# A change to a kernel

A Trainium2 kernel in raw Bass. Each change is traced through the code before it is run; then its result is given, and at the end why.

## The inputs

From the reference program:

~~~python
kernel_name = 'mk_perceiver_d1_seqx_r4_95a5ed'
~~~

The reference program's inputs, by name, type and shape:

~~~text
x: float32 [32, 64, 256]
ctx_1024: float32 [32, 256, 256]
L0_attn_W_in: float32 [256, 4256]
L0_attn_conv_w: float32 [2176, 1, 4]
L0_attn_conv_b: float32 [2176]
L0_attn_A_log: float32 [32]
L0_attn_D_param: float32 [32]
L0_attn_dt_bias: float32 [32]
L0_attn_norm_w: float32 [2048]
L0_attn_W_out: float32 [2048, 256]
L0_ffn_gate_W: float32 [256, 8]
L0_ffn_W1: float32 [8, 256, 128]
L0_ffn_b1: float32 [8, 128]
L0_ffn_W2: float32 [8, 128, 256]
L0_ffn_b2: float32 [8, 256]
L0_ffn_Ws1: float32 [256, 128]
L0_ffn_bs1: float32 [128]
L0_ffn_Ws2: float32 [128, 256]
L0_ffn_bs2: float32 [256]
L0_ffn_route_scale: float32 []
~~~

## The kernel

This version passes the check below. Parts that the changes do not touch are left out, as marked.

~~~python
from contextlib import ExitStack
import concourse.bass as bass
from concourse import mybir
F32 = mybir.dt.float32
F16 = mybir.dt.float16
ALU = mybir.AluOpType
ACT = mybir.ActivationFunctionType
AX_X = mybir.AxisListType.X
P = 128
NB, T, D = 32, 64, 256
S = 256
KC = D // P
NT = NB * T // P
PAIR = P // T
# ... lines 15 to 22 left out
GT = 4
NG = NT // GT
GB = GT * PAIR
GN = GT * P
HEADS, HD, NS, TAPS = 32, 64, 64, 4
INNER = HEADS * HD
CT = INNER // P
# ... lines 30 to 36 stand in the diff
def perceiver(nc, x, ctx_rows, W_in, conv_w, conv_b, A_log, D_param, dt_bias, norm_w, W_out,
              gate_W, W1, b1, W2, b2, Ws1, bs1, Ws2, bs2, route_scale, out):
    x_rows = x.rearrange("b t d -> (b t) d").rearrange("(n p) d -> p n d", p=P)
    out_rows = out.rearrange("b t d -> (b t) d").rearrange("(n p) d -> p n d", p=P)
    ctx_tiles = ctx_rows.rearrange("b (h p) d -> p b h d", p=P)
    dist = nc.dram_tensor("distances", (NB, T, S), F32, kind="Internal").ap()
    dist_rows = dist.rearrange("b j i -> (b j) i")
    with ExitStack() as ctx:
# ... lines 45 to 48 left out
        bank = [ctx.enter_context(nc.psum_tensor(f"bank{i}", [P, 512], F32)) for i in range(8)]
        p_x, p_z, p_t, p_s, p_y0, p_y1, p_o0, p_o1 = bank
        ident = sb("ident", [P, P])
# ... lines 52 to 58 left out
        row_id = sb("row_id", [P, KC])
# ... lines 60 to 62 left out
        w_in = sb("w_in", [P, KC, PROJ])
        w_out = sb("w_out", [P, CT, D])
        b_1 = sb("b_1", [P, E + 1])
        b_2 = sb("b_2", [E + 1, D])
        w_gate = sb("w_gate", [P, KC, E])
        cw = sb("cw", [P, CT, TAPS])
        cb = sb("cb", [P, CT])
        cw_bc = sb("cw_bc", [NS, 2, TAPS])
        cb_bc = sb("cb_bc", [NS, 2])
# ... lines 72 to 76 left out
        X = sb("X", [P, NT, D])
        bn = sb("bn", [P, GT, 6])
        mv = sb("mv", [P, GT, 2])
        sd = sb("sd", [P, GT])
        rs = sb("rs", [P, GT])
        cr = sb("cr", [P, CR, PAIR, 2, D])
# ... lines 83 to 110 left out
        class Chain:
            def __init__(self, engine, sem_):
                self.engine, self.sem, self.base, self.n = engine, sem_, 0, 0
            def link(self, ins, bare=False):
                ins.then_inc(self.sem, 1)
                self.n += 1
                self.engine.wait_ge(self.sem, self.base + self.n)
                if bare:
                    self.engine.memset(spare[:, :], 0.0)
            def enter(self, i, per):
                self.start, self.per = self.base + self.n, per
                self.base, self.n = self.start + i * per, 0
            def leave(self, count):
                assert self.n == self.per, (self.n, self.per)
                self.base, self.n = self.start + count * self.per, 0
        def wait(engine, sem_, value):
            if not isinstance(value, int) or value > 0:
                engine.wait_ge(sem_, value)
        def carrier(pe, psum):
            pe.matmul(psum[:, 0:1], lhsT=ones16[:, :], rhs=ones16[:, 0:1], start=True, stop=True)
        inner = ExitStack()
        with inner:
            def tb(name, shape, dt=F32):
                return inner.enter_context(nc.sbuf_tensor(name, shape, dt))
            xn = tb("a_xn", [P, 2, D])
            sq = tb("a_sqj", [P, D])
            sqd = tb("a_sqd", [P, 2 * PAIR, D])
# ... lines 138 to 143 left out
            xt = tb("a_xt", [P, 2, KC, P])
            ct_t = tb("a_ct", [P, 2, PAIR, KC, S])
            dd = tb("a_dd", [P, 2, S])
            ds = tb("a_ds", [P, 2, S])
# ... lines 148 to 163 left out
            def ahead(engine, fetch, finish):
# ... lines 165 to 172 left out
                with engine.Fori(1, a_it - 1) as it:
# ... lines 174 to 177 left out
            with nc.Block() as block:
                @block.gpsimd
                def _(pool):
# ... lines 181 to 186 left out
                    ch.link(pool.memset(ident[:, :], 0.0))
                    ch.link(pool.affine_select(out=ident[:, :], in_=ident[:, :], compare_op=ALU.not_equal,
# ... lines 189 to 200 left out
                    for h in range(KC):
# ... lines 202 to 222 left out
                def _(sp):
                    sp.dma_start(X[:, :, :], x_rows).then_inc(s_x, 16)
                    def load(n, k, before):
# ... lines 226 to 228 left out
                        sp.dma_start(cr[:, k], ctx_tiles[:, bass.ds(n * PAIR, PAIR)]).then_inc(ctx_in[k], 16)
                    def weights():
# ... lines 231 to 233 left out
                        n = ld(w_in[:, :, :], W_in.rearrange("(c p) n -> p c n", p=P))
# ... lines 235 to 239 left out
                        n += ld(w_gate[:, :, :], gate_W.rearrange("(c p) e -> p c e", p=P))
# ... lines 241 to 243 left out
                        n += ld(cw_bc[:, :, :], cwf[INNER:, :].rearrange("(c p) k -> p c k", p=NS))
                        n += ld(cb_bc[:, :], conv_b[INNER:].rearrange("(c p) -> p c", p=NS))
# ... lines 246 to 253 left out
                    def store(n, par):
                        wait(sp, a_root, n + 1)
                        sp.dma_start(dist_rows[bass.ds(n * P, P), :], ds[:, par, :]).then_inc(dist_out[par], 16)
                    for k in range(CR):
                        load(k, k, 0)
                    with sp.Fori(0, a_it - 1) as it:
# ... lines 260 to 274 left out
                    with sp.Fori(0, CHUNKS) as c:
                        sp.wait_ge(b_step, c + 1)
                        for g in range(BLOCKS):
                            sp.dma_start(table[:, bass.ds((g * TABLE - g * CHUNK + c * CHUNK) * BI, CHUNK * BI)],
                                         dn_view[32 * g:32 * g + 32, bass.ds(c * (2 * CHUNK * BI), CHUNK * BI)]
# ... lines 280 to 282 left out
                def _(v):
                    ch = Chain(v, dve_done)
                    v.wait_ge(s_x, 16)
                    for t in range(NT):
                        v.bn_stats(bn_a[:, t, :], X[:, t, :]).then_inc(dve_done, 1)
                        ch.n += 1
                    v.wait_ge(dve_done, ch.n)
                    for t in range(NT - 1):
                        v.bn_aggr(mv_a[:, t, :], bn_a[:, t, :])
                    v.bn_aggr(mv_a[:, NT - 1, :], bn_a[:, NT - 1, :]).then_inc(a_norm, 1)
                    v.wait_ge(a_sd, 1)
                    ch.link(v.reciprocal(rs_a[:, :], sd_a[:, :]))
                    def fetch(n, k, inside):
# ... lines 296 to 298 left out
                        v.tensor_scalar(xn[:, par, :], X[:, bass.ds(n, 1), :].rearrange("p o d -> p (o d)"),
                                        mv_a[:, bass.ds(n, 1), 0:1].rearrange("p o d -> p (o d)"),
                                        rs_a[:, bass.ds(n, 1)], ALU.subtract, ALU.mult).then_inc(a_rows_t, 1)
                        for b in range(PAIR):
# ... lines 303 to 306 left out
                            if b == 0:
# ... lines 308 to 310 left out
                                for h in range(2):
                                    ins = v.tensor_tensor_reduce(sqd[:, h, :], cr[:, k, 0, h, :], cr[:, k, 0, h, :], 1.0, 0.0,
                                                                 ALU.mult, ALU.add, aa[:, k, 0, h:h + 1])
                                ins.then_inc(a_aa, 1)
                    def clamp(n, k):
# ... lines 316 to 319 left out
                        v.tensor_scalar(dd[:, par, :], bank[4 + par][:, 0:S], bb[:, bass.ds(n, 1)], 0.0,
                                        ALU.add, ALU.max).then_inc(a_clamp, 1)
                    ahead(v, fetch, clamp)
                    v.wait_ge(s_const, 1)
                    def do(ins):
                        ins.then_inc(dve_done, 1)
# ... lines 326 to 329 left out
                    def choices(c):
# ... lines 331 to 334 left out
                        yield
                        r = do(v.tensor_tensor(rk[:, :, :], up, diag, ALU.is_ge))
                        yield
                        a = do(v.tensor_tensor(ak[:, :, :], diag, left, ALU.is_le))
                        yield
                        need(r)
                        q = do(v.tensor_tensor(qk[:, :, :], qk[:, :, :], rk[:, :, :], ALU.max))
                        yield
                        need(a)
                        e = do(v.scalar_tensor_tensor(ek[:, :, :], ak[:, :, :], -0.5, blk_id[:, :, :], ALU.mult, ALU.add))
                        yield
                        need(e)
                        w = do(v.tensor_tensor(Wk[:, :, 1:BI + 1], qk[:, :, :], ek[:, :, :], ALU.mult))
                        yield
                        need(w)
                        n = do(v.tensor_tensor_scan(Nk[:, :, :].rearrange("p c i -> p (c i)"),
                                                    mk[:, :, :].rearrange("p c i -> p (c i)"),
                                                    Wk[:, :, :].rearrange("p c i -> p (c i)"), 0.0, ALU.mult, ALU.max))
                        yield
                        need(n)
                        dst = dn_view[:, c * (2 * CHUNK * BI):c * (2 * CHUNK * BI) + CHUNK * BI]
                        v.tensor_tensor(dst.rearrange("p (c i) -> p c i", i=BI), Nk[:, :, 1:BI + 1], Nk[:, :, 0:BI],
                                        ALU.subtract).then_inc(b_step, 1)
# ... lines 358 to 360 left out
                        yield
                    moves, row = iter(()), 0
                    for c in range(CHUNKS):
                        if c * CHUNK % (T // 4) == 0 and c * CHUNK < T:
                            v.wait_ge(dist_in[c * CHUNK // (T // 4)], 16 * BLOCKS)
                        for u in range(CHUNK):
# ... lines 367 to 370 left out
                            next(moves, None)
                            need(low)
                            row = do(v.tensor_tensor_scan(R[:, s + 1, 1:BI + 1], m1[:, :], Dk[:, s, :], R[:, s + 1, 0:1],
                                                          ALU.min, ALU.add))
                            next(moves, None)
# ... lines 376 to 382 left out
                    for _ in moves:
                        pass
                    v.wait_ge(s_table, 16 * BLOCKS * CHUNKS)
                    for j in range(T - 1, 0, -1):
                        ch.link(v.scalar_tensor_tensor(junk[:, :, :], lookup_id[:, :].rearrange("b (g i) -> b g i", g=BLOCKS),
                                                       Hpath[:, j + 1:j + 2], tab[:, :, j, :], ALU.is_le, ALU.mult,
                                                       accum_out=Hpath[:, j:j + 1]))
                    v.tensor_tensor(Hd[:, :, :],
                                    Hpath[:, :].rearrange("b (o j) -> b o j", o=1).broadcast_to([NB, NB, T + 1]),
                                    ident[0:NB, 0:NB].rearrange("b (c o) -> b c o", o=1).broadcast_to([NB, NB, T + 1]),
                                    ALU.mult).then_inc(s_path, 1)
                    v.wait_ge(s_w, 16 * N_W)
                    for w in (cw[:, :, :], cb[:, :], cw_bc[:, :, :], cb_bc[:, :]):
                        v.tensor_scalar(w, w, 0.5, None, ALU.mult)
                    for c in range(CT):
                        v.tensor_scalar(w_out[:, c, :], w_out[:, c, :], nw[:, c:c + 1], None, ALU.mult)
                @block.scalar
                def _(act):
# ... lines 401 to 403 left out
                    def fetch(n, k, inside):
# ... lines 405 to 407 left out
                        act.activation(sq[:, :], xn[:, par, :], ACT.Square, accum_out=bb[:, bass.ds(n, 1)]).then_inc(a_sq, 1)
                        act.wait_ge(a_x_t, n + 1)
                        wait(act, a_mm, n - 1)
                        act.activation(xt[:, par].rearrange("p c i -> p (c i)"), bank[par][:, 0:KC * P], ACT.Copy,
# ... lines 412 to 415 left out
                        for h in range(2):
                            ins = act.activation(sqd[:, 2 + h, :], cr[:, k, 1, h, :], ACT.Square, accum_out=aa[:, k, 1, h:h + 1])
                        ins.then_inc(a_aa_act, 1)
                    def root(n, k):
# ... lines 420 to 422 left out
                        act.activation(ds[:, par, :], dd[:, par, :], ACT.Sqrt).then_inc(a_root, 1)
# ... lines 424 to 427 left out
                def _(pe):
                    pe.wait_ge(s_const, 1)
                    def fetch(n, k, inside):
# ... lines 431 to 433 left out
                        for c in range(KC):
                            mm = pe.transpose(bank[par][:, P * c:P * c + P], xn[:, par, P * c:P * c + P], ident[:, :])
                        mm.then_inc(a_x_t, 1)
                        pe.wait_ge(ctx_in[k], inside * 16 + 16)
                        for b in range(PAIR):
                            wait(pe, a_c, n * 2 - 2 + b + 1)
                            for c in range(KC):
                                for h in range(2):
                                    mm = pe.transpose(bank[2 + b][:, S * c + P * h:S * c + P * h + P],
                                                      cr[:, k, b, h, P * c:P * c + P], ident[:, :])
                            mm.then_inc(a_c_t, 1)
                    def products(n, k):
# ... lines 446 to 450 left out
                        for b in range(PAIR):
                            pe.wait_ge(a_c, n * 2 + b + 1)
                            q = slice(T * b, T * b + T)
                            for c in range(KC):
                                pe.matmul(bank[4 + par][q, 0:S], lhsT=xt[:, par, c, q], rhs=ct_t[:, par, b, c, :],
                                          start=(c == 0), stop=False)
                            for h in range(2):
                                mm = pe.matmul(bank[4 + par][q, P * h:P * h + P],
                                               lhsT=aa[:, k, b, h:h + 1].broadcast_to([P, T]), rhs=ident[:, :],
                                               start=False, stop=(h == 1))
                        mm.then_inc(a_mm, 1)
                    ahead(pe, fetch, products)
        def buf(name, shape, dt=F32):
            return sb("d_" + name, shape, dt)
        w_1 = sb("w_1", [P, KC, E + 1, H])
        w_2 = sb("w_2", [P, E + 1, D])
        U = buf("U", [P, 2, GN])
# ... lines 468 to 473 stand in the diff
        dtl = buf("dtl", [P, GT, HEADS])
        dte = buf("dte", [P, GT, HEADS])
        dtd = buf("dtd", [P, GT, HEADS])
        dt_ = buf("dt", [P, GT, HEADS])
        da = buf("da", [P, GT, HEADS])
# ... lines 479 to 485 stand in the diff
        th = buf("th", [P, 2, GN])
        xc = buf("xc", [P, RING, GN])
        zth = buf("zth", [P, 2, GN])
        zs = buf("zs", [P, RING, GN])
        xd = buf("xd", [P, 2, GT, 2, HD])
        steps = buf("steps", [P, 2, GT, 2, T])
        decay = buf("decay", [P, 2, GT, 2, T])
        M = buf("M", [P, 2, GT, 2, T])
        y1 = buf("y1", [P, 2, GN])
        yg = buf("yg", [P, 2, GN])
        ysq = U
        accq = buf("accq", [P, GN])
        e_g = buf("e_g", [P, GT, E])
        sc = buf("sc", [P, GT, E])
        cmp_ = buf("cmp", [P, GT, E, E])
        cmp2 = buf("cmp2", [P, GT, E, E])
        cnt = buf("cnt", [P, GT, E])
# ... lines 503 to 509 stand in the diff
                 "o_mm ssq r_sd logits sig gate_ready gate_t gt_ready h_mm h_done f_mm f_acc d_chain out_done act_link").split()
        sm = {n: sem("d_" + n) for n in names}
        AL = "p (q t) -> p q t"
        SHARE = E
        order = [SHARE] + list(range(E))
# ... lines 515 to 520 stand in the diff
                for k in range(CR):
                    sp.dma_start(cr[:, k], ctx_tiles[:, PAIR * k:PAIR * k + PAIR]).then_inc(ctx_in[k], 16)
                for c in range(KC):
                    sp.dma_start(w_1[:, c, 0:E, :], W1[:, P * c:P * c + P, :].rearrange("e p h -> p e h")).then_inc(s_we, 16)
                    sp.dma_start(w_1[:, c, E, :], Ws1[P * c:P * c + P, :]).then_inc(s_we, 16)
                sp.dma_start(w_2[:, 0:E, :], W2.rearrange("e h d -> h e d")).then_inc(s_we, 16)
                sp.dma_start(w_2[:, E, :], Ws2).then_inc(s_we, 16)
                with sp.Fori(0, NG - 1) as g:
                    for k in range(CR):
                        sp.wait_ge(sm["expanded"], g * GT + k + 1)
                        sp.dma_start(cr[:, k], ctx_tiles[:, bass.ds(((g + 1) * GT + k) * PAIR, PAIR)]).then_inc(ctx_in[k], 16)
                    sp.wait_ge(sm["f_acc"], (g + 1) * PER_F + 1)
                    sp.dma_start(out_rows[:, bass.ds(g * GT, GT), :], X[:, bass.ds(g * GT, GT), :]).then_inc(sm["out_done"], 16)
                sp.wait_ge(sm["f_acc"], NG * PER_F + 1)
                sp.dma_start(out_rows[:, NT - GT:NT, :], X[:, NT - GT:NT, :]).then_inc(sm["out_done"], 16)
                sp.wait_ge(sm["out_done"], 16 * NG)
            @block.tensor
            def _(pe):
                pe.wait_ge(s_path, 1)
                pe.wait_ge(sm["d_const"], 1)
                def ln_transpose(g, u):
# ... lines 542 to 564 stand in the diff
                        for c in range(KC):
                            mm = pe.matmul(p_t[:, HEADS * t:HEADS * t + HEADS], lhsT=XT[:, c, P * t:P * t + P],
# ... lines 567 to 577 stand in the diff
                        for k in range(KC):
                            mm = pe.matmul(p_x[:, :], lhsT=w_in[:, k, x_ch(c):x_ch(c) + P], rhs=XT[:, k, :],
                                           start=(k == 0), stop=(k == KC - 1))
                        mm.then_inc(sm["x_proj"], 1)
                        if c >= 1:
                            pe.wait_ge(sm["zs_done"], g * CT + c)
                        for k in range(KC):
                            mm = pe.matmul(p_z[:, :], lhsT=w_in[:, k, z_ch(c):z_ch(c) + P], rhs=XT[:, k, :],
                                           start=(k == 0), stop=(k == KC - 1))
                        mm.then_inc(sm["z_proj"], 1)
                    def segments(c):
# ... lines 589 to 591 left out
                        pe.matmul(p_s[:, :], lhsT=later[:, :], rhs=steps[:, c % 2].rearrange("p q h t -> p (q h t)"),
                                  start=True, stop=True).then_inc(sm["seg"], 1)
                    def turn(c):
# ... lines 595 to 597 left out
                        for t in range(GT):
                            mm = pe.transpose(p_t[:, P * t:P * t + P], xc[:, c % RING, P * t:P * t + P], ident[:, :])
                        mm.then_inc(sm["x_t"], 1)
                    def mix(c):
# ... lines 602 to 605 left out
                        carrier(pe, p_y0)
                        for t in range(GT):
                            for b in range(PAIR):
                                q = slice(T * b, T * b + T)
                                for h in range(2):
                                    mm = pe.matmul((p_y0, p_y1)[b][HD * h:HD * h + HD, T * t:T * t + T],
                                                   lhsT=xd[q, c % 2, t, h, :], rhs=M[q, c % 2, t, h, :],
                                                   start=True, stop=True)
                        mm.then_inc(sm["y_mm"], 1)
                    def output(c):
                        pe.wait_ge(sm["yg_done"], g * CT + c + 1)
                        for t in range(GT):
                            mm = pe.matmul((p_o0, p_o1)[t // 2][:, D * (t % 2):D * (t % 2) + D],
# ... lines 619 to 632 stand in the diff
                            project(k)
                            segments(k)
                        if 1 <= k <= CT:
                            turn(k - 1)
                        if 2 <= k <= CT + 1:
                            mix(k - 2)
                        if k >= 3:
                            output(k - 3)
                    pe.wait_ge(sm["accq_done"], g * CT + CT)
# ... lines 642 to 653 stand in the diff
                        e = order[n]
# ... lines 655 to 661 stand in the diff
                        e = order[n]
                        pe.wait_ge(sm["h_done"], g * (E + 1) + n + 1)
                        if n >= 2:
                            pe.wait_ge(sm["f_acc"], g * PER_F + 2 + GT * (n - 2) + 1)
                        if n == 0:
                            pe.wait_ge(sm["gt_ready"], g + 1)
                        for t in range(GT):
                            o = ((p_y0, p_y1), (p_o0, p_o1))[n % 2][t // 2][:, D * (t % 2):D * (t % 2) + D]
                            mm = pe.matmul(o, lhsT=hh[:, n % 2, P * t:P * t + P], rhs=w_2[:, e, :], start=True, stop=(n > 0))
                            if n == 0:
                                mm = pe.matmul(o, lhsT=gT[:, P * t:P * t + P], rhs=b_2[:, :], start=False, stop=True)
                        mm.then_inc(sm["f_mm"], 1)
                    pe.wait_ge(s_we, 16 * (2 * KC + 2))
                    hidden(0)
                    hidden(1)
                    pe.wait_ge(sm["gate_ready"], g + 1)
                    for t in range(GT):
                        mm = pe.transpose(p_s[0:E + 1, P * t:P * t + P], gate[:, t, :], ident[:, :])
                    mm.then_inc(sm["gate_t"], 1)
                    for n in range(E + 1):
# ... lines 682 to 711 stand in the diff
                            act.wait_ge(sm["conv_done"], g * CT + c - 1)
                        if c >= 2:
                            act.wait_ge(sm["xc_done"], g * CT + c - 1)
                        px = p_x[:, :].rearrange(AL, t=T)
                        act.activation(raw[:, c % 2, :, PAD:], px, ACT.Copy)
                        act.activation(acc[:, c % 2], px, ACT.Identity, bias=cb[:, c:c + 1],
                                       scale=cw[:, c, PAD:TAPS]).then_inc(sm["x_acc"], 1)
                    def tanh_z(c):
# ... lines 720 to 722 left out
                        act.activation(zth[:, c % 2], p_z[:, :], ACT.Tanh, scale=0.5).then_inc(sm["zth_done"], 1)
                    def decays(c):
# ... lines 725 to 727 left out
                        act.activation(decay[:, c % 2].rearrange("p q h t -> p (q h t)"), p_s[:, :],
                                       ACT.Exp).then_inc(sm["e_done"], 1)
                    def tanh_x(c):
# ... lines 731 to 733 left out
                        act.activation(th[:, c % 2].rearrange(AL, t=T), acc[:, c % 2], ACT.Tanh).then_inc(sm["th_done"], 1)
# ... lines 735 to 739 left out
                    for k in range(CT + 3):
                        if k < CT:
                            take_x(k)
                            tanh_z(k)
                            decays(k)
                            tanh_x(k)
                        if k >= 3:
# ... lines 747 to 753 stand in the diff
                    for n in range(E + 1):
                        act.wait_ge(sm["h_mm"], g * (E + 1) + n + 1)
                        if n >= 2:
# ... lines 757 to 762 stand in the diff
                pool.wait_ge(sm["pads"], 1)
                pool.memset(raw[:, :, :, 0:PAD], 0.0)
                pool.memset(gate[:, :, E:E + 1], 1.0).then_inc(sm["d_const"], 1)
                with pool.Fori(0, NG) as g:
                    pool.wait_ge(sm["dt_ready"], g + 1)
                    def make_steps(c):
                        if c >= 2:
                            pool.wait_ge(sm["seg"], g * CT + c - 1)
                        pool.tensor_tensor(steps[:, c % 2],
                                           da[:, :, 2 * c:2 * c + 2].rearrange("p q (h o) -> p q h o", o=1).broadcast_to([P, GT, 2, T]),
                                           tri[:, :].rearrange("p (a b t) -> p a b t", a=1, b=1).broadcast_to([P, GT, 2, T]),
                                           ALU.mult).then_inc(sm["r_done"], 1)
                    def make_mix(c):
# ... lines 776 to 780 left out
                        pool.tensor_tensor(M[:, c % 2], decay[:, c % 2],
                                           G[:, :, :].rearrange("p q (o t) -> p q o t", o=1).broadcast_to([P, GT, 2, T]),
                                           ALU.mult).then_inc(sm["m_done"], 1)
                    def gate_y(c):
# ... lines 785 to 788 left out
                        pool.tensor_tensor(yg[:, c % 2], y1[:, c % 2], zs[:, c % RING], ALU.mult).then_inc(sm["yg_done"], 1)
                    def sum_squares(c):
                        pool.wait_ge(sm["sq_done"], g * CT + c + 1)
                        if c == 0:
                            pool.tensor_tensor(accq[:, :], ysq[:, 0], zero[:, :].broadcast_to([P, GN]), ALU.add).then_inc(sm["accq_done"], 1)
                        else:
                            pool.wait_ge(sm["accq_done"], g * CT + c)
                            pool.tensor_tensor(accq[:, :], accq[:, :], ysq[:, c % 2], ALU.add).then_inc(sm["accq_done"], 1)
# ... lines 797 to 804 left out
                        if k >= 3:
                            sum_squares(k - 3)
            @block.vector
            def _(v):
                ch = Chain(v, sm["d_chain"])
# ... lines 810 to 833 stand in the diff
                    ch.link(ins)
                    for h in range(2):
# ... lines 836 to 851 stand in the diff
                    ch.link(v.tensor_tensor(dtd[:, :, :], dtd[:, :, :], dte[:, :, :], ALU.add))
                    ch.link(v.tensor_tensor(dtl[:, :, :], dtl[:, :, :], dte[:, :, :], ALU.add))
                    ch.link(v.reciprocal(dtd[:, :, :], dtd[:, :, :]))
                    ch.link(v.tensor_tensor(dtl[:, :, :], dtl[:, :, :], dtu[:, :, :], ALU.mult))
                    ch.link(v.tensor_tensor(dtl[:, :, :], dtl[:, :, :], dtd[:, :, :], ALU.mult))
                    ch.link(v.scalar_tensor_tensor(dt_[:, :, :], dtv[:, :, :], 0.0, dtl[:, :, :], ALU.max, ALU.add))
                    v.scalar_tensor_tensor(da[:, :, :], dt_[:, :, :], -1.0,
                                           a_exp[:, :].rearrange("p (o h) -> p o h", o=1).broadcast_to([P, GT, HEADS]),
                                           ALU.mult, ALU.mult).then_inc(sm["dt_ready"], 1)
                    for j in range(2):
                        v.wait_ge(sm["bc_in"], g * 2 + j + 1)
                        for k in range(PAD - 1, -1, -1):
                            ins = v.scalar_tensor_tensor(bc_acc[:, j], bc_raw[:, j, :, k:k + T], cw_bc[:, j, k:k + 1],
                                                         bc_acc[:, j], ALU.mult, ALU.add)
# ... lines 866 to 879 stand in the diff
                            a = acc[:, c % 2]
                            ins = v.scalar_tensor_tensor(a, raw[:, c % 2, :, k:k + T], cw[:, c, k:k + 1], a, ALU.mult, ALU.add)
                            if k:
                                ch.link(ins)
                        ins.then_inc(sm["conv_done"], 1)
                    def silu_z(c):
                        v.wait_ge(sm["zth_done"], g * CT + c + 1)
                        if c >= RING:
                            v.wait_ge(sm["yg_done"], g * CT + c - RING + 1)
                        v.scalar_tensor_tensor(zs[:, c % RING], zth[:, c % 2], 1.0, p_z[:, :], ALU.add,
                                               ALU.mult).then_inc(sm["zs_done"], 1)
                    def silu_x(c):
                        v.wait_ge(sm["th_done"], g * CT + c + 1)
                        if c >= RING:
                            v.wait_ge(sm["x_t"], g * CT + c - RING + 1)
                        v.scalar_tensor_tensor(xc[:, c % RING].rearrange(AL, t=T), th[:, c % 2].rearrange(AL, t=T), 1.0,
                                               acc[:, c % 2], ALU.add, ALU.mult).then_inc(sm["xc_done"], 1)
                    def scale_x(c):
# ... lines 898 to 900 left out
                        v.tensor_tensor(xd[:, c % 2], p_t[:, :].rearrange("p (q h d) -> p q h d", q=GT, h=2),
                                        dt_[:, :, 2 * c:2 * c + 2].rearrange("p q (h o) -> p q h o", o=1).broadcast_to([P, GT, 2, HD]),
                                        ALU.mult).then_inc(sm["xd_done"], 1)
                    def skip_x(c):
# ... lines 905 to 907 left out
                        for b in range(PAIR):
                            xv = xc[:, c % RING].rearrange("p (q b t) -> p q b t", q=GT, b=PAIR)[:, :, b, :]
                            yv = y1[:, c % 2].rearrange("p (q b t) -> p q b t", q=GT, b=PAIR)[:, :, b, :]
                            ins = v.scalar_tensor_tensor(yv, xv, d_ch[:, c:c + 1],
                                                         (p_y0, p_y1)[b][:, 0:GT * T].rearrange("p (q t) -> p q t", t=T),
                                                         ALU.mult, ALU.add)
                        ins.then_inc(sm["y_done"], 1)
# ... lines 915 to 920 left out
                        if k < CT:
                            silu_x(k)
                        if 2 <= k <= CT + 1:
                            skip_x(k - 2)
                    v.wait_ge(sm["r_sd"], g + 1)
# ... lines 926 to 935 stand in the diff
                    ch.link(v.tensor_scalar(sc[:, :, :], e_g[:, :, :], rsc[:, 0:1], None, ALU.mult))
                    mine = sc[:, :, :].rearrange("p q (e o) -> p q e o", o=1).broadcast_to([P, GT, E, E])
                    other = sc[:, :, :].rearrange("p q (o f) -> p q o f", o=1).broadcast_to([P, GT, E, E])
                    v.tensor_tensor(cmp_[:, :, :, :], other, mine, ALU.is_equal).then_inc(sm["d_chain"], 1)
                    ch.n += 1
                    ch.link(v.tensor_tensor(cmp2[:, :, :, :], other, mine, ALU.is_gt))
                    ch.link(v.tensor_tensor(cmp_[:, :, :, :], cmp_[:, :, :, :],
                                            below[:, :, :].rearrange("p (o e) f -> p o e f", o=1).broadcast_to([P, GT, E, E]), ALU.mult))
                    ch.link(v.tensor_tensor(cmp_[:, :, :, :], cmp_[:, :, :, :], cmp2[:, :, :, :], ALU.add))
                    ch.link(v.tensor_reduce(cnt[:, :, :], cmp_[:, :, :, :], AX_X, ALU.add))
                    ch.link(v.scalar_tensor_tensor(e_g[:, :, :], cnt[:, :, :], 2.0, sc[:, :, :], ALU.is_lt, ALU.mult))
                    ch.link(v.tensor_reduce(tot[:, :], e_g[:, :, :], AX_X, ALU.add))
                    ch.link(v.reciprocal(tot[:, :], tot[:, :]))
                    v.tensor_tensor(gate[:, :, 0:E], e_g[:, :, :],
                                    tot[:, :].rearrange("p (q o) -> p q o", o=1).broadcast_to([P, GT, E]),
                                    ALU.mult).then_inc(sm["gate_ready"], 1)
                    v.wait_ge(sm["gate_t"], g + 1)
                    v.tensor_copy(gT[:, :], p_s[0:E + 1, :]).then_inc(sm["gt_ready"], 1)
                    for n in range(E + 1):
                        v.wait_ge(sm["f_mm"], g * (E + 1) + n + 1)
                        banks = ((p_y0, p_y1), (p_o0, p_o1))[n % 2]
                        if n == 0:
                            for h in range(2):
                                xx = X[:, bass.ds(g * GT + 2 * h, 2), :]
# ... lines 960 to 973 stand in the diff
def kernel(**inputs):
    import numpy as _np
    import concourse.bacc as _bacc
    from concourse import mybir as _mybir
# ... lines 978 to 986 left out
    args.append(nc.dram_tensor("out_dram", (NB, T, D), F32, kind="ExternalOutput").ap())
# ... lines 988 to 990 left out
~~~

## The check

Each version is built for the chip and then run in the instruction-level simulator with its race detector on. The run must end, and the outputs must be finite and agree with the reference within bounds. A version can fail by a data race, a semaphore race, a deadlock, NaN or inf, wrong values, a read of memory that it has not written, or a refusal by the build. The simulator fills memory that was never written with NaN and refuses most reads of bytes that still belong to an earlier tile.

## Change 1, to the kernel above

~~~diff
--- before.py
+++ after.py
@@ -30,7 +30,7 @@
 PROJ = 2 * INNER + 2 * NS + HEADS
 E, H = 8, 128
 PAD = TAPS - 1
-RING = 4
+RING = 3
 CR = 4
 N_W = 17
 CHAIN_D = 64
@@ -468,6 +468,7 @@
         mask = buf("mask", [P, 2, GB, T])
         xg = buf("xg", [P, GT, D])
         XT = buf("XT", [P, KC, GN])
+        XF = buf("XF", [P, KC, GN])
         dtv = buf("dtv", [P, GT, HEADS])
         dtn = buf("dtn", [P, GT, HEADS])
         dtu = buf("dtu", [P, GT, HEADS])
@@ -479,7 +480,7 @@
         bc_raw = buf("bc_raw", [NS, 2, GB, T + PAD])
         bc_acc = buf("bc_acc", [NS, 2, GB, T])
         bc_th = buf("bc_th", [NS, 2, GB, T])
-        BC = buf("BC", [NS, 2, GB, T])
+        BC = bc_acc
         G = buf("G", [P, GT, T])
         raw = buf("raw", [P, 2, GB, T + PAD])
         acc = buf("acc", [P, 2, GB, T])
@@ -503,7 +504,7 @@
         tot = buf("tot", [P, GT])
         gate = buf("gate", [P, GT, E + 1])
         gT = bc_th[0:E + 1, 0].rearrange("p q t -> p (q t)")
-        hh = mask[:, :, :, :].rearrange("p h b t -> p h (b t)")
+        hh = buf("hh", [P, 2, GN])
         names = ("d_const pads spread mask_ready expanded ln_var ln_sd ln_rows ln_t ln_xt_a ln_xt_v dt_logit dt_neg dt_ln "
                  "dt_ready bc_proj bc_in bc_conv bc_tanh bc_ready g_mm g_ready x_proj z_proj x_acc conv_done th_done "
                  "xc_done zth_done zs_done x_t xd_done r_done seg e_done m_done y_mm y_done yg_done sq_done accq_done "
@@ -515,6 +516,24 @@
         PER_F = 2 + GT * E
         x_ch = lambda c: INNER + P * c
         z_ch = lambda c: P * c
+        PE_PARTS = (1, 1, 1, 0, 1, 1, 1, 0, 1)
+        ACT_PARTS = (0, 0, 0, 0, 1, 1, 1, 1, 1)
+        DVE_PARTS = (1, 0, 1, 1, 1, 1, 1, 0, 1)
+        def groups(engine, prepare, mamba, experts, chain=None, per=0):
+            for _ in prepare(0):
+                pass
+            mamba(0)
+            with engine.Fori(1, NG) as g:
+                if chain:
+                    chain.enter(g - 1, per)
+                parts = prepare(g)
+                experts(g - 1, parts)
+                for _ in parts:
+                    pass
+                mamba(g)
+                if chain:
+                    chain.leave(NG - 1)
+            experts(NG - 1, iter(()))
         with nc.Block() as block:
             @block.sync
             def _(sp):
@@ -542,23 +561,26 @@
                     for t in range(GT):
                         pe.wait_ge(sm["ln_rows"], (g * 2 + u) * GT + t + 1)
                         for c in range(KC):
-                            mm = pe.transpose((p_x, p_z)[c][:, P * t:P * t + P], xg[:, t, P * c:P * c + P], ident[:, :])
+                            mm = pe.transpose(((p_t, p_s), (p_x, p_z))[u][c][:, P * t:P * t + P], xg[:, t, P * c:P * c + P], ident[:, :])
                     mm.then_inc(sm["ln_t"], 1)
-                with pe.Fori(0, NG) as g:
-                    pe.wait_ge(sm["f_acc"], g * PER_F + 1)
+                def prepare(g):
                     pe.matmul(p_t[:, :], lhsT=ones16[:, :], rhs=Hd[:, bass.ds(g * GB, GB), 1:T + 1], start=True, stop=True)
                     pe.matmul(p_s[:, :], lhsT=ones16[:, :], rhs=Hd[:, bass.ds(g * GB, GB), 0:T], start=True,
                               stop=True).then_inc(sm["spread"], 1)
+                    yield
                     pe.wait_ge(sm["mask_ready"], g + 1)
                     for t in range(GT):
                         pe.wait_ge(ctx_in[t], 16 * (NT // CR) + g * 16 + 16)
                         for b in range(PAIR):
                             for h in range(2):
-                                mm = pe.matmul((p_x, p_z, p_y0, p_y1)[t][T * b:T * b + T, 0:D],
+                                mm = pe.matmul((p_t, p_s)[t // 2][T * b:T * b + T, D * (t % 2):D * (t % 2) + D],
                                                lhsT=mask[:, h, PAIR * t + b, :], rhs=cr[:, t, b, h, :],
                                                start=(h == 0), stop=(h == 1))
                         mm.then_inc(sm["expanded"], 1)
+                        if t % 2:
+                            yield
                     ln_transpose(g, 0)
+                    yield
                     pe.wait_ge(sm["ln_xt_a"], g * 2 + 1)
                     pe.wait_ge(sm["ln_xt_v"], g * 2 + 1)
                     for t in range(GT):
@@ -567,11 +589,24 @@
                                            rhs=w_in[:, c, PROJ - HEADS:PROJ], start=(c == 0), stop=(c == KC - 1))
                     mm.then_inc(sm["dt_logit"], 1)
                     for j in range(2):
+                        if j:
+                            yield
+                            pe.wait_ge(sm["dt_neg"], g + 1)
                         o = 2 * INNER + NS * j
                         for c in range(KC):
-                            mm = pe.matmul((p_y0, p_y1)[j][0:NS, :], lhsT=w_in[:, c, o:o + NS], rhs=XT[:, c, :],
+                            mm = pe.matmul((p_s, p_t)[j][0:NS, :], lhsT=w_in[:, c, o:o + NS], rhs=XT[:, c, :],
                                            start=(c == 0), stop=(c == KC - 1))
                         mm.then_inc(sm["bc_proj"], 1)
+                    yield
+                    for b in range(GB):
+                        if b == 0:
+                            pe.wait_ge(sm["bc_ready"], g * 2 + 2)
+                            pe.wait_ge(sm["dt_ready"], g + 1)
+                            carrier(pe, p_s)
+                        mm = pe.matmul(p_s[T * (b % 2):T * (b % 2) + T, T * (b // 2):T * (b // 2) + T],
+                                       lhsT=BC[:, 0, b, :], rhs=BC[:, 1, b, :], start=True, stop=True)
+                    mm.then_inc(sm["g_mm"], 1)
+                def mamba(g):
                     def project(c):
                         if c >= 1:
                             pe.wait_ge(sm["x_acc"], g * CT + c)
@@ -619,14 +654,7 @@
                                            lhsT=yg[:, c % 2, P * t:P * t + P], rhs=w_out[:, c, :],
                                            start=(c == 0 and t % 2 == 0), stop=(c == CT - 1), skip_group_check=True)
                         mm.then_inc(sm["o_mm"], 1)
-                    for b in range(GB):
-                        if b == 0:
-                            pe.wait_ge(sm["bc_ready"], g * 2 + 2)
-                            pe.wait_ge(sm["dt_ready"], g + 1)
-                            carrier(pe, p_s)
-                        mm = pe.matmul(p_s[T * (b % 2):T * (b % 2) + T, T * (b // 2):T * (b // 2) + T],
-                                       lhsT=BC[:, 0, b, :], rhs=BC[:, 1, b, :], start=True, stop=True)
-                    mm.then_inc(sm["g_mm"], 1)
+                    pe.wait_ge(sm["f_acc"], g * PER_F + 1)
                     pe.wait_ge(sm["g_ready"], g + 1)
                     for k in range(CT + 3):
                         if k < CT:
@@ -642,12 +670,13 @@
                     for t in range(GT):
                         mm = pe.matmul(p_t[:, t:t + 1], lhsT=accq[:, P * t:P * t + P], rhs=ones[:, :], start=True, stop=True)
                     mm.then_inc(sm["ssq"], 1)
+                def experts(g, others):
                     ln_transpose(g, 1)
                     pe.wait_ge(sm["ln_xt_a"], g * 2 + 2)
                     pe.wait_ge(sm["ln_xt_v"], g * 2 + 2)
                     for t in range(GT):
                         for c in range(KC):
-                            mm = pe.matmul(p_t[:, E * t:E * t + E], lhsT=XT[:, c, P * t:P * t + P], rhs=w_gate[:, c, :],
+                            mm = pe.matmul(p_t[:, E * t:E * t + E], lhsT=XF[:, c, P * t:P * t + P], rhs=w_gate[:, c, :],
                                            start=(c == 0), stop=(c == KC - 1))
                     mm.then_inc(sm["logits"], 1)
                     def hidden(n):
@@ -655,7 +684,7 @@
                         if n >= 2:
                             pe.wait_ge(sm["h_done"], g * (E + 1) + n - 1)
                         for c in range(KC):
-                            mm = pe.matmul((p_x, p_z)[n % 2][:, :], lhsT=w_1[:, c, e, :], rhs=XT[:, c, :],
+                            mm = pe.matmul((p_x, p_z)[n % 2][:, :], lhsT=w_1[:, c, e, :], rhs=XF[:, c, :],
                                            start=(c == 0), stop=(c == KC - 1))
                         mm.then_inc(sm["h_mm"], 1)
                     def down(n):
@@ -682,30 +711,41 @@
                         down(n)
                         if n + 2 < E + 1:
                             hidden(n + 2)
+                        for _ in range(PE_PARTS[n]):
+                            next(others, None)
+                groups(pe, prepare, mamba, experts)
             @block.scalar
             def _(act):
                 act.wait_ge(sm["d_const"], 1)
-                def ln_act(g, u):
+                def ln_root(g, u):
                     act.wait_ge(sm["ln_var"], g * 2 + u + 1)
                     act.activation(sd[:, :], mv[:, :, 1], ACT.Sqrt, bias=eps1[:, :]).then_inc(sm["ln_sd"], 1)
+                def ln_take(g, u):
                     act.wait_ge(sm["ln_t"], g * 2 + u + 1)
-                    act.activation(XT[:, 0, :], p_x[:, :], ACT.Copy).then_inc(sm["ln_xt_a"], 1)
-                with act.Fori(0, NG) as g:
-                    act.wait_ge(sm["f_acc"], g * PER_F + 1)
-                    ln_act(g, 0)
+                    act.activation((XT, XF)[u][:, 0, :], (p_t, p_x)[u][:, :], ACT.Copy).then_inc(sm["ln_xt_a"], 1)
+                def prepare(g):
+                    ln_root(g, 0)
+                    yield
+                    ln_take(g, 0)
+                    yield
                     act.wait_ge(sm["dt_neg"], g + 1)
                     act.activation(dtu[:, :, :], dtn[:, :, :], ACT.Exp).then_inc(sm["act_link"], 1)
                     act.wait_ge(sm["act_link"], g + 1)
                     act.activation(dtl[:, :, :], dtu[:, :, :], ACT.Ln, bias=ones[:, :]).then_inc(sm["dt_ln"], 1)
                     for j in range(2):
+                        if j:
+                            yield
                         act.wait_ge(sm["bc_proj"], g * 2 + j + 1)
-                        pj = (p_y0, p_y1)[j][0:NS, :].rearrange(AL, t=T)
+                        pj = (p_s, p_t)[j][0:NS, :].rearrange(AL, t=T)
                         act.activation(bc_raw[:, j, :, PAD:], pj, ACT.Copy)
                         act.activation(bc_acc[:, j], pj, ACT.Identity, bias=cb_bc[:, j:j + 1],
                                        scale=cw_bc[:, j, PAD:TAPS]).then_inc(sm["bc_in"], 1)
+                    yield
                     for j in range(2):
                         act.wait_ge(sm["bc_conv"], g * 2 + j + 1)
                         act.activation(bc_th[:, j], bc_acc[:, j], ACT.Tanh).then_inc(sm["bc_tanh"], 1)
+                def mamba(g):
+                    act.wait_ge(sm["f_acc"], g * PER_F + 1)
                     def take_x(c):
                         act.wait_ge(sm["x_proj"], g * CT + c + 1)
                         if c >= 2:
@@ -747,7 +787,9 @@
                             square(k - 3)
                     act.wait_ge(sm["ssq"], g + 1)
                     act.activation(sd[:, :], p_t[:, 0:GT], ACT.Sqrt, bias=eps4[:, :], scale=1.0 / INNER).then_inc(sm["r_sd"], 1)
-                    ln_act(g, 1)
+                def experts(g, others):
+                    ln_root(g, 1)
+                    ln_take(g, 1)
                     act.wait_ge(sm["logits"], g + 1)
                     act.activation(e_g[:, :, :], p_t[:, 0:GT * E].rearrange("p (q e) -> p q e", e=E), ACT.Exp,
                                    scale=-1.0).then_inc(sm["sig"], 1)
@@ -757,6 +799,9 @@
                             act.wait_ge(sm["f_mm"], g * (E + 1) + n - 1)
                         act.activation(hh[:, n % 2], (p_x, p_z)[n % 2][:, :], ACT.Gelu,
                                        bias=b_1[:, order[n]:order[n] + 1]).then_inc(sm["h_done"], 1)
+                        for _ in range(ACT_PARTS[n]):
+                            next(others, None)
+                groups(act, prepare, mamba, experts)
             @block.gpsimd
             def _(pool):
                 pool.memset(bc_raw[:, :, :, 0:PAD], 0.0).then_inc(sm["pads"], 1)
@@ -810,24 +855,25 @@
                 v.memset(spare[:, :], 0.0).then_inc(sm["f_acc"], 1)
                 v.wait_ge(sm["f_acc"], 1)
                 v.wait_ge(sm["d_const"], 1)
-                with v.Fori(0, NG) as g:
-                    ch.enter(g, CHAIN_D)
-                    def xtile(t):
-                        return X[:, bass.ds(g * GT + t, 1), :].rearrange("p o d -> p (o d)")
-                    def ln(u):
-                        for t in range(GT):
-                            ins = v.bn_stats(bn[:, t, :], xtile(t))
-                        ch.link(ins, bare=True)
-                        for t in range(GT):
-                            ins = v.bn_aggr(mv[:, t, :], bn[:, t, :])
-                        ins.then_inc(sm["ln_var"], 1)
-                        v.wait_ge(sm["ln_sd"], g * 2 + u + 1)
-                        ch.link(v.reciprocal(rs[:, :], sd[:, :]))
-                        for t in range(GT):
-                            v.tensor_scalar(xg[:, t, :], xtile(t), mv[:, t, 0:1], rs[:, t:t + 1], ALU.subtract,
-                                            ALU.mult).then_inc(sm["ln_rows"], 1)
-                        v.wait_ge(sm["ln_t"], g * 2 + u + 1)
-                        v.tensor_copy(XT[:, 1, :], p_z[:, :]).then_inc(sm["ln_xt_v"], 1)
+                def xtile(g, t):
+                    return X[:, bass.ds(g * GT + t, 1), :].rearrange("p o d -> p (o d)")
+                def ln_stats(g):
+                    for t in range(GT):
+                        ins = v.bn_stats(bn[:, t, :], xtile(g, t))
+                    ch.link(ins, bare=True)
+                    for t in range(GT):
+                        ins = v.bn_aggr(mv[:, t, :], bn[:, t, :])
+                    ins.then_inc(sm["ln_var"], 1)
+                def ln_rows(g, u):
+                    v.wait_ge(sm["ln_sd"], g * 2 + u + 1)
+                    ch.link(v.reciprocal(rs[:, :], sd[:, :]))
+                    for t in range(GT):
+                        v.tensor_scalar(xg[:, t, :], xtile(g, t), mv[:, t, 0:1], rs[:, t:t + 1], ALU.subtract,
+                                        ALU.mult).then_inc(sm["ln_rows"], 1)
+                def ln_take(g, u):
+                    v.wait_ge(sm["ln_t"], g * 2 + u + 1)
+                    v.tensor_copy((XT, XF)[u][:, 1, :], (p_s, p_z)[u][:, :]).then_inc(sm["ln_xt_v"], 1)
+                def prepare(g):
                     v.wait_ge(sm["spread"], g + 1)
                     for h in range(2):
                         ins = v.tensor_scalar(U[:, h, :], p_t[:, :], row_id[:, h:h + 1], None, ALU.is_ge)
@@ -836,16 +882,23 @@
                         ins = v.scalar_tensor_tensor(mask[:, h].rearrange("p b t -> p (b t)"), p_s[:, :], row_id[:, h:h + 1],
                                                      U[:, h, :], ALU.is_le, ALU.mult)
                     ins.then_inc(sm["mask_ready"], 1)
+                    yield
                     for t in range(GT):
                         v.wait_ge(sm["expanded"], g * GT + t + 1)
-                        ins = v.tensor_tensor(xtile(t), xtile(t), (p_x, p_z, p_y0, p_y1)[t][:, 0:D], ALU.add)
+                        ins = v.tensor_tensor(xtile(g, t), xtile(g, t), (p_t, p_s)[t // 2][:, D * (t % 2):D * (t % 2) + D], ALU.add)
                     ch.link(ins, bare=True)
-                    ln(0)
+                    ln_stats(g)
+                    yield
+                    ln_rows(g, 0)
+                    yield
+                    ln_take(g, 0)
+                    yield
                     v.wait_ge(sm["dt_logit"], g + 1)
                     ch.link(v.tensor_tensor(dtv[:, :, :], p_t[:, 0:GT * HEADS].rearrange("p (q h) -> p q h", h=HEADS),
                                             dtb[:, :].rearrange("p (o h) -> p o h", o=1).broadcast_to([P, GT, HEADS]), ALU.add))
                     v.scalar_tensor_tensor(dtn[:, :, :], dtv[:, :, :], -1.0, dtv[:, :, :], ALU.mult,
                                            ALU.min).then_inc(sm["dt_neg"], 1)
+                    yield
                     v.wait_ge(sm["dt_ln"], g + 1)
                     ch.link(v.tensor_scalar(dtd[:, :, :], dtu[:, :, :], 1.0, -1.0, ALU.add, ALU.add))
                     ch.link(v.tensor_scalar(dte[:, :, :], dtd[:, :, :], 0.0, None, ALU.is_equal))
@@ -866,14 +919,17 @@
                             if k:
                                 ch.link(ins)
                         ins.then_inc(sm["bc_conv"], 1)
+                    yield
                     for j in range(2):
                         v.wait_ge(sm["bc_tanh"], g * 2 + j + 1)
                         v.scalar_tensor_tensor(BC[:, j], bc_th[:, j], 1.0, bc_acc[:, j], ALU.add,
                                                ALU.mult).then_inc(sm["bc_ready"], 1)
+                    yield
                     v.wait_ge(sm["g_mm"], g + 1)
                     v.tensor_tensor(G[:, :, :], p_s[:, 0:GT * T].rearrange("p (q t) -> p q t", t=T),
                                     tri[:, :].rearrange("p (o t) -> p o t", o=1).broadcast_to([P, GT, T]),
                                     ALU.mult).then_inc(sm["g_ready"], 1)
+                def mamba(g):
                     def conv(c):
                         v.wait_ge(sm["x_acc"], g * CT + c + 1)
                         for k in range(PAD - 1, -1, -1):
@@ -926,10 +982,13 @@
                     ch.link(v.reciprocal(rs[:, :], sd[:, :]))
                     v.wait_ge(sm["o_mm"], g * CT + CT)
                     for t in range(GT):
-                        ins = v.scalar_tensor_tensor(xtile(t), (p_o0, p_o1)[t // 2][:, D * (t % 2):D * (t % 2) + D],
-                                                     rs[:, t:t + 1], xtile(t), ALU.mult, ALU.add)
+                        ins = v.scalar_tensor_tensor(xtile(g, t), (p_o0, p_o1)[t // 2][:, D * (t % 2):D * (t % 2) + D],
+                                                     rs[:, t:t + 1], xtile(g, t), ALU.mult, ALU.add)
                     ch.link(ins, bare=True)
-                    ln(1)
+                    ln_stats(g)
+                def experts(g, others):
+                    ln_rows(g, 1)
+                    ln_take(g, 1)
                     v.wait_ge(sm["sig"], g + 1)
                     ch.link(v.tensor_scalar(e_g[:, :, :], e_g[:, :, :], 1.0, None, ALU.add))
                     ch.link(v.reciprocal(e_g[:, :, :], e_g[:, :, :]))
@@ -960,14 +1019,15 @@
                                 v.tensor_tensor(xx, xx, banks[h][:, :].rearrange("p (q d) -> p q d", q=2),
                                                 ALU.add).then_inc(sm["f_acc"], 1)
                             v.wait_ge(sm["f_acc"], g * PER_F + 2 + 1)
-                            continue
-                        for t in range(GT):
+                        for t in range(GT if n else 0):
                             if n >= 2:
                                 v.wait_ge(sm["f_acc"], g * PER_F + 2 + GT * (n - 2) + t + 1 + 1)
-                            v.scalar_tensor_tensor(xtile(t), banks[t // 2][:, D * (t % 2):D * (t % 2) + D],
-                                                   gate[:, t, order[n]:order[n] + 1], xtile(t), ALU.mult,
+                            v.scalar_tensor_tensor(xtile(g, t), banks[t // 2][:, D * (t % 2):D * (t % 2) + D],
+                                                   gate[:, t, order[n]:order[n] + 1], xtile(g, t), ALU.mult,
                                                    ALU.add).then_inc(sm["f_acc"], 1)
-                    ch.leave(NG)
+                        for _ in range(DVE_PARTS[n]):
+                            next(others, None)
+                groups(v, prepare, mamba, experts, ch, CHAIN_D)
 _INS = ["x", "ctx_1024", "L0_attn_W_in", "L0_attn_conv_w", "L0_attn_conv_b", "L0_attn_A_log", "L0_attn_D_param",
         "L0_attn_dt_bias", "L0_attn_norm_w", "L0_attn_W_out", "L0_ffn_gate_W", "L0_ffn_W1", "L0_ffn_b1", "L0_ffn_W2",
         "L0_ffn_b2", "L0_ffn_Ws1", "L0_ffn_bs1", "L0_ffn_Ws2", "L0_ffn_bs2", "L0_ffn_route_scale"]
~~~

### Trace

1. Diff in order.
 - `RING` goes from 4 to 3 (`xc`, `zs`).
 - `XF` is new, `BC` aliases `bc_acc`, and `hh` gets its own buffer.
 - `groups` peels prepare(0) and mamba(0), loops g = 1..3 with prepare(g) woven into experts(g-1), then runs experts(3). The parts tables place the pieces.
 - PE: spread, expansion, first transpose, dt logits, B/C projection and the G product move into `prepare`, on banks `p_t`/`p_s` only. Expansion changes from four banks to `(p_t, p_s)[t // 2]`, columns `D * (t % 2)`. Experts read `XF`.
 - ACT and DVE: `ln` is split into root, stats, rows and take. The `f_acc` wait moves to `mamba`. The DVE chain enters with g-1.

2. Space. Saved per partition: `xc` 2048 + `zs` 2048 + `BC` 4096 = 8192 bytes. Added: `XF` 2·512·4 = 4096 and `hh` 4096, so 8192. The net is zero.

3. RING = 3. Could a slot be overwritten early? `silu_x(c)` waits `x_t` for c-3, and `skip_x(c-3)`, one trip earlier on DVE, is covered by the wait for `yg_done` of c-3 in `silu_z(c)`, which comes before `silu_x(c)`. `silu_z(c)` waits `yg_done` for c-3, whose input `y_done` came from trip c-1. Both guards are written in terms of `RING`, so they follow the new depth.

4. Counts. NT = 16, NG = 4, `PER_F` = 34: two `f_acc` increments at n = 0 and four at each of n = 1..8, after the initial 1. The DVE chain per trip still holds one prepare, one experts and one mamba. `start` absorbs the links of the peeled prepare(0) and mamba(0), so base = start + (g-1)·64 agrees with the old count of 64.

5. Deadlock, running the parts by hand. PE pieces: n=0 spread, 1 and 2 expansion, 4 transpose, 5 dt and B, 6 C, 8 G. DVE: 0 mask, 2 add and stats, 3 rows, 4 take, 5 `dt_neg`, 6 conv, 8 BC, then G as leftover. ACT: 4 root, 5 take, 6 dt and B, 7 C, 8 tanh.
 - DVE n=3 needs `ln_sd` from ACT n=4, which needs hidden(4) (PE n=2) and `f_mm` for down(2). Both are earlier.
 - PE n=4 needs `h_done` for 4 (ACT n=4, before its piece) and the rows from DVE n=3.
 - DVE n=6 needs `bc_in` for j=1 from ACT n=7, which needs hidden(7) (PE n=5) and the C projection (PE n=6).
 - PE n=8 needs `f_acc` for n=6, incremented before DVE's conv piece, then `bc_ready` from DVE n=8, which needs `f_mm` of down(8), already issued.
 - Context: sync's trip 0 loads group 1 after `expanded` 1..4, before it waits for `f_acc` 35, so prepare(1) can run.
 No cycle appears.

6. Aliases. `gT` lies in `bc_th`; ACT's tanh at n=8 follows its wait for `f_mm` of down(7), so down(0) has read `gT`. `BC = bc_acc` is rewritten by DVE after `bc_tanh`, elementwise at the same address; the next ACT write follows a later `bc_proj` from PE, after G's matmuls in program order. `mask` no longer overlaps `hh`. `U` shares `ysq`, but DVE reaches it only after `r_sd`, which follows `accq_done`. `xg`, `sd`, `rs` and `mv` alternate by the `ln_t`, `ln_sd` and `ln_var` waits.

7. First reads in the peeled prepare(0). PE has lost its `f_acc` wait there. `Hd` and `ones16` are covered by `s_path` and the const waits. `w_in` is first used after `ln_rows`, which DVE signals after its `s_w` wait. ACT reads `cw_bc` after `dt_neg`. These are ordered.

8. Banks between stages. Spread into `p_t`/`p_s` in experts follows `gt_ready`, hence the logits and gate copies are finished. Expansion waits `mask_ready`; the transpose waits `ln_rows`, after the adds; the dt logits wait both `ln_xt` signals; C into `p_t` waits `dt_neg`; G waits `bc_ready`. The handovers of whole banks hold.

9. Inside the expansion, the per-tile signal needs its own look. PE: `mm = pe.matmul((p_t, p_s)[t // 2][T * b:T * b + T, D * (t % 2):...` and after each t `mm.then_inc(sm["expanded"], 1)`. DVE: `v.wait_ge(sm["expanded"], g * GT + t + 1)` then `v.tensor_tensor(xtile(g, t), xtile(g, t), (p_t, p_s)[t // 2]...`. For prepare(0): t=0 fills `p_t` columns 0..255 on partitions 0..127, and `expanded` reaches 1. DVE, already at that wait, reads those columns. Is PE held meanwhile? Its next line for t=1 is only `pe.wait_ge(ctx_in[1], ...)`, a load completed or independent of DVE; then four matmuls write `p_t` columns 256..511, all four quadrants.

10. So DVE's read and PE's write meet in the same 2 KiB bank and the same quadrants with no wait between them. The bytes are disjoint (0..1023 against 1024..2047), but the Trainium skill's PSUM page states that a TensorE write and a VectorE read of one bank × quadrant collide even at disjoint columns, raising an error and giving wrong reads. The `yield` after odd t does nothing in prepare(0), where the parts run straight through. Before the change the four tiles stood in `p_x, p_z, p_y0, p_y1`, so a per-tile signal was enough.

11. Later trips. Tiles 0 and 1 are done before down(2), whose `f_mm` DVE awaits at n=2, so `p_t` is safe there. Tiles 2 and 3 follow down(2): after `expanded` 4g+3, DVE may read `p_s` columns 0..255 while PE writes columns 256..511 for t=3. The same conflict stands in every trip.

12. Weighing. Schedule, counts, aliases and space close. The earliest fault is in prepare(0): the add of tile 0 from `p_t` against the matmuls of tile 1 into `p_t`, then the same on `p_s`. The byte ranges differ, so values could survive a check that compares only bytes, but a detector counting bank conflicts should report it. The forecast is a race on the PSUM bank.

Verdict before the run: it fails with a data race (chance of passing: 17 in 100).

### Result

The version failed with a data race.

~~~text
PsumBankConflict: PSUM bank conflict (core 0): DVE READ(bank2) and the earlier PE WRITE(bank2) both use PSUM bank 2, partitions 0-31, and nothing orders them: the earlier instruction is PE instruction #296 and engine DVE is only synchronized with PE instructions through #294.
Prior Instruction I-2295 :  PE Matmult out=[dt.float32@bank2_set+256:[[512, 64], [1, 256]]] in=[dt.float32@cr_set+1280:[[4096, 128], [1, 256]], dt.float32@d_mask_set+640:[[1024, 128], [1, 64]]] start_tensor_calc=False stop_tensor_calc=True tile_size=(128, 64) tile_position=(0, 0) 
Current Instruction I-4996 : DVE TensorTensor wait:S[d_expanded]>=1 out=[dt.float32@X_set:[[4096, 128], [1, 256]]] in=[dt.float32@X_set:[[4096, 128], [1, 256]], dt.float32@bank2_set:[[512, 128], [1, 256]]] op=AluOpType.add 
~~~

## Trying a fix

Steps 9 and 10 found this fault. The message puts DVE's add on `bank2_set`, which is `p_t`, after `d_expanded` >= 1, against PE #296, tile 1's matmul at `bank2_set+256`, with DVE synchronized only through #294. The add must wait until both tiles of a bank are finished; step 11's `p_s` pair needs the same.

~~~diff
--- before.py
+++ after.py
@@ -885,5 +885,5 @@
                     yield
                     for t in range(GT):
-                        v.wait_ge(sm["expanded"], g * GT + t + 1)
+                        v.wait_ge(sm["expanded"], g * GT + t // 2 * 2 + 2)
                         ins = v.tensor_tensor(xtile(g, t), xtile(g, t), (p_t, p_s)[t // 2][:, D * (t % 2):D * (t % 2) + D], ALU.add)
                     ch.link(ins, bare=True)
~~~

The waits become 4g+2 for tiles 0 and 1 and 4g+4 for tiles 2 and 3, so each bank is complete before DVE reads it. PE returns to `p_t` only after `ln_rows`, behind the adds. No count or buffer changes. PE reaches `expanded` 4g+4 without needing the adds, and the old code already waited for that value, so no cycle is added. The remaining risk is another ordering or numeric fault in the woven schedule that this conflict hid. Chance of passing: 84 in 100.

The patched version passed the check.

The run confirms that the patched version passes; it was not run on a chip. The patch cures the fault: both tiles of a bank are written before either is read. It gives up the overlap of the add of tile 0 with the matmuls of tile 1, and that of tile 2 with tile 3, which two engines sharing a bank and its quadrants may not have. The waits of tiles 1 and 3 keep their values. The printed lines show no other place to mend.

## Why change 1 failed

The rule comes from the Trainium skill's PSUM page: a TensorE write and a VectorE read of one bank and quadrant collide even at disjoint columns. Where the two overlap in time, the chip raises an error and the reads mostly return wrong data, so a chip can be harmed too. Before the change, `(p_x, p_z, p_y0, p_y1)[t]` gave each tile its own bank, so the per-tile wait sufficed.

The trace in hindsight. Steps 9 and 10 decided it, naming the very pair. Step 11's `p_s` conflict in later trips has the same cause and the repair covers it; the failing run stopped before reaching it, so no run showed it.

Step 6 is false in "follows its wait for `f_mm` of down(7)": at n=8 the wait is `g * (E + 1) + n - 1`, seven increments of that trip, so down(6). Its conclusion that down(0) has read `gT` holds.

The patched version contains the rest of the change, so no fault of deadlock, aliases, ring depth or first reads came up in the simulator.

To carry over. When tiles that had a PSUM bank each are packed two to a bank, check every per-tile signal: in each quadrant that both engines touch, the read and the other tile's write must be ordered, since disjoint columns do not separate two engines. Either the reader waits until the writer has finished the tiles of that bank, as in this patch, or the writer waits for the read before it writes the next tile.
